# Phase 1 rework: placement semaphores for the rotated keys and queries, order of the sync engine's work, place of the last normalisation, and side of three constants

A Trainium2 kernel in raw Bass, reviewed for correctness before it was run.

## The reference

~~~python
import numpy as np
import jax
import jax.numpy as jnp
def _softmax(x, axis=-1):
    return jax.nn.softmax(x, axis=axis)
def _gelu(x):
    return jax.nn.gelu(x, approximate=True)
def _silu(x):
    return jax.nn.silu(x)
def _sigmoid(x):
    return jax.nn.sigmoid(x)
def _layernorm(x, axis=-1, eps=1e-05):
    m = jnp.mean(x, axis=axis, keepdims=True)
    v = jnp.var(x, axis=axis, keepdims=True)
    return (x - m) / jnp.sqrt(v + eps)
def _scatter_add(tgt, idx, src, axis=0):
    return tgt.at[idx].add(src)
def _segment_sum(src, seg, n):
    return jax.ops.segment_sum(src, seg, n)
kernel_name = 'mk_sandwich_d2_jaxref_r4_c20565'
def setup_inputs(seed: int=0):
    np.random.seed(seed)
    _w = jnp.asarray
    def _L0_attn_setup():
        import jax, jax.numpy as jnp
        import numpy as np
        import math
        B, T, D, H = (4, 512, 256, 16)
        HD = D // H
        ROPE_BASE = 10000.0
        def apply_rope(x):
            t, hd = (x.shape[2], x.shape[3])
            half = hd // 2
            theta = 1.0 / ROPE_BASE ** (jnp.arange(0, hd, 2, dtype=jnp.float32) / hd)
            pos = jnp.arange(1, t + 1, dtype=jnp.float32)
            ang = pos[:, None] * theta[None, :]
            ang = jnp.concatenate([ang, ang], axis=-1)
            sin, cos = (jnp.sin(ang), jnp.cos(ang))
            rot = jnp.concatenate([-x[..., half:], x[..., :half]], axis=-1)
            return x * cos[None, None, :, :] + rot * sin[None, None, :, :]
        key = jax.random.key(seed)
        ks = jax.random.split(key, 9)
        s = 1.0 / math.sqrt(D)
        return {'x': jax.random.normal(ks[0], (B, T, D), dtype=jnp.float32), 'Wq': jax.random.normal(ks[1], (D, D), dtype=jnp.float32) * s, 'bq': jax.random.normal(ks[2], (D,), dtype=jnp.float32) * 0.01, 'Wk': jax.random.normal(ks[3], (D, D), dtype=jnp.float32) * s, 'bk': jax.random.normal(ks[4], (D,), dtype=jnp.float32) * 0.01, 'Wv': jax.random.normal(ks[5], (D, D), dtype=jnp.float32) * s, 'bv': jax.random.normal(ks[6], (D,), dtype=jnp.float32) * 0.01, 'Wo': jax.random.normal(ks[7], (D, D), dtype=jnp.float32) * s, 'bo': jax.random.normal(ks[8], (D,), dtype=jnp.float32) * 0.01}
    _L0_attn_in = _L0_attn_setup()
    def _L0_ffn_setup():
        import jax, jax.numpy as jnp
        import numpy as np
        DIM = 256
        HIDDEN = 768
        SCALE = 1.0 / 127.0
        def _dequant(w_int, dtype):
            return w_int.astype(dtype) * jnp.asarray(SCALE, dtype)
        key = jax.random.key(seed)
        k_x, k_g, k_u, k_d = jax.random.split(key, 4)
        x = jax.random.normal(k_x, (4, 512, DIM), dtype=jnp.float32)
        w_gate = jax.random.randint(k_g, (HIDDEN, DIM), -127, 128, dtype=jnp.int32)
        w_up = jax.random.randint(k_u, (HIDDEN, DIM), -127, 128, dtype=jnp.int32)
        w_down = jax.random.randint(k_d, (DIM, HIDDEN), -127, 128, dtype=jnp.int32)
        return {'x': x, 'w_gate': w_gate, 'w_up': w_up, 'w_down': w_down}
    _L0_ffn_in = _L0_ffn_setup()
    def _L1_attn_setup():
        import jax, jax.numpy as jnp
        import numpy as np
        B, N, D = (2, 512, 256)
        H, DH = (16, 64)
        SOFTCLAMP = 50.0
        SCALE = DH ** (-0.5)
        key = jax.random.key(seed)
        ks = jax.random.split(key, 5)
        std = D ** (-0.5)
        return {'x': jax.random.normal(ks[0], (B, N, D), dtype=jnp.float32), 'Wq': jax.random.normal(ks[1], (H * DH, D), dtype=jnp.float32) * std, 'Wk': jax.random.normal(ks[2], (H * DH, D), dtype=jnp.float32) * std, 'Wv': jax.random.normal(ks[3], (H * DH, D), dtype=jnp.float32) * std, 'Wo': jax.random.normal(ks[4], (D, H * DH), dtype=jnp.float32) * std}
    _L1_attn_in = _L1_attn_setup()
    def _L1_ffn_setup():
        import jax, jax.numpy as jnp
        import numpy as np
        DIM = 256
        def _reference_tuple_inner(x, W_r, W_k, W_v, mu_r, mu_k):
            B, T, C = x.shape
            x_prev = jnp.concatenate([jnp.zeros((B, 1, C), x.dtype), x[:, :-1, :]], axis=1)
            xr = mu_r * x + (1.0 - mu_r) * x_prev
            xk = mu_k * x + (1.0 - mu_k) * x_prev
            r = jax.nn.sigmoid(jnp.einsum('btc,dc->btd', xr, W_r))
            k = jnp.einsum('btc,dc->btd', xk, W_k)
            k_act = jnp.square(jax.nn.relu(k))
            out = r * jnp.einsum('btc,dc->btd', k_act, W_v)
            new_state = x[:, -1, :]
            return (out, new_state)
        key = jax.random.key(seed)
        ks = jax.random.split(key, 6)
        B, T, C = (8, 512, DIM)
        x = jax.random.normal(ks[0], (B, T, C), dtype=jnp.float32)
        s = 1.0 / np.sqrt(C)
        W_r = jax.random.uniform(ks[1], (C, C), jnp.float32, -s, s)
        W_k = jax.random.uniform(ks[2], (C, C), jnp.float32, -s, s)
        W_v = jax.random.uniform(ks[3], (C, C), jnp.float32, -s, s)
        mu_r = jax.random.uniform(ks[4], (C,), jnp.float32)
        mu_k = jax.random.uniform(ks[5], (C,), jnp.float32)
        return {'x': x, 'W_r': W_r, 'W_k': W_k, 'W_v': W_v, 'mu_r': mu_r, 'mu_k': mu_k}
    _L1_ffn_in = _L1_ffn_setup()
    _d = {'L0_attn_x': _L0_attn_in['x'], 'L0_attn_Wq': _L0_attn_in['Wq'], 'L0_attn_bq': _L0_attn_in['bq'], 'L0_attn_Wk': _L0_attn_in['Wk'], 'L0_attn_bk': _L0_attn_in['bk'], 'L0_attn_Wv': _L0_attn_in['Wv'], 'L0_attn_bv': _L0_attn_in['bv'], 'L0_attn_Wo': _L0_attn_in['Wo'], 'L0_attn_bo': _L0_attn_in['bo'], 'L0_ffn_w_gate': _L0_ffn_in['w_gate'], 'L0_ffn_w_up': _L0_ffn_in['w_up'], 'L0_ffn_w_down': _L0_ffn_in['w_down'], 'L1_attn_Wq': _L1_attn_in['Wq'], 'L1_attn_Wk': _L1_attn_in['Wk'], 'L1_attn_Wv': _L1_attn_in['Wv'], 'L1_attn_Wo': _L1_attn_in['Wo'], 'L1_ffn_W_r': _L1_ffn_in['W_r'], 'L1_ffn_W_k': _L1_ffn_in['W_k'], 'L1_ffn_W_v': _L1_ffn_in['W_v'], 'L1_ffn_mu_r': _L1_ffn_in['mu_r'], 'L1_ffn_mu_k': _L1_ffn_in['mu_k']}
    _x0 = _d['L0_attn_x']
    _d['L0_attn_x'] = jax.random.normal(jax.random.fold_in(jax.random.key(seed), 1), (8, 512, 256), dtype=_x0.dtype)
    del _x0
    return _d
def reference(L0_attn_x, L0_attn_Wq, L0_attn_bq, L0_attn_Wk, L0_attn_bk, L0_attn_Wv, L0_attn_bv, L0_attn_Wo, L0_attn_bo, L0_ffn_w_gate, L0_ffn_w_up, L0_ffn_w_down, L1_attn_Wq, L1_attn_Wk, L1_attn_Wv, L1_attn_Wo, L1_ffn_W_r, L1_ffn_W_k, L1_ffn_W_v, L1_ffn_mu_r, L1_ffn_mu_k):
    def _L0_attn_ref(x, Wq, bq, Wk, bk, Wv, bv, Wo, bo):
        import jax, jax.numpy as jnp
        import numpy as np
        import math
        B, T, D, H = (4, 512, 256, 16)
        HD = D // H
        ROPE_BASE = 10000.0
        def apply_rope(x):
            t, hd = (x.shape[2], x.shape[3])
            half = hd // 2
            theta = 1.0 / ROPE_BASE ** (jnp.arange(0, hd, 2, dtype=jnp.float32) / hd)
            pos = jnp.arange(1, t + 1, dtype=jnp.float32)
            ang = pos[:, None] * theta[None, :]
            ang = jnp.concatenate([ang, ang], axis=-1)
            sin, cos = (jnp.sin(ang), jnp.cos(ang))
            rot = jnp.concatenate([-x[..., half:], x[..., :half]], axis=-1)
            return x * cos[None, None, :, :] + rot * sin[None, None, :, :]
        b, t, d = x.shape
        h, hd = (H, HD)
        q = x @ Wq.T + bq
        k = x @ Wk.T + bk
        v = x @ Wv.T + bv
        split = lambda z: z.reshape(b, t, h, hd).transpose(0, 2, 1, 3)
        q, k, v = (split(q), split(k), split(v))
        q = apply_rope(q)
        k = apply_rope(k)
        scale = math.sqrt(hd)
        att = jnp.einsum('bhqd,bhkd->bhqk', q, k) / scale
        mask = jnp.tril(jnp.ones((t, t), dtype=bool))
        att = jnp.where(mask[None, None, :, :], att, -jnp.inf)
        att = jax.nn.softmax(att, axis=-1)
        y = jnp.einsum('bhqk,bhkd->bhqd', att, v)
        y = y.transpose(0, 2, 1, 3).reshape(b, t, d)
        y = y @ Wo.T + bo
        return y
    def _L0_ffn_ref(x, w_gate, w_up, w_down):
        import jax, jax.numpy as jnp
        import numpy as np
        DIM = 256
        HIDDEN = 768
        SCALE = 1.0 / 127.0
        def _dequant(w_int, dtype):
            return w_int.astype(dtype) * jnp.asarray(SCALE, dtype)
        wg = _dequant(w_gate, x.dtype)
        wu = _dequant(w_up, x.dtype)
        wd = _dequant(w_down, x.dtype)
        gate = jnp.einsum('bsd,hd->bsh', x, wg)
        up = jnp.einsum('bsd,hd->bsh', x, wu)
        h = jax.nn.silu(gate) * up
        return jnp.einsum('bsh,dh->bsd', h, wd)
    def _L1_attn_ref(x, Wq, Wk, Wv, Wo):
        import jax, jax.numpy as jnp
        import numpy as np
        B, N, D = (2, 512, 256)
        H, DH = (16, 64)
        SOFTCLAMP = 50.0
        SCALE = DH ** (-0.5)
        b, n, _ = x.shape
        q = jnp.einsum('bnd,fd->bnf', x, Wq).reshape(b, n, H, DH).transpose(0, 2, 1, 3)
        k = jnp.einsum('bnd,fd->bnf', x, Wk).reshape(b, n, H, DH).transpose(0, 2, 1, 3)
        v = jnp.einsum('bnd,fd->bnf', x, Wv).reshape(b, n, H, DH).transpose(0, 2, 1, 3)
        sim = jnp.einsum('bhid,bhjd->bhij', q, k) * SCALE
        sim = SOFTCLAMP * jnp.tanh(sim / SOFTCLAMP)
        causal = jnp.tril(jnp.ones((n, n), dtype=bool))
        sim = jnp.where(causal, sim, jnp.finfo(sim.dtype).min)
        attn = jax.nn.softmax(sim, axis=-1)
        out = jnp.einsum('bhij,bhjd->bhid', attn, v)
        out = out.transpose(0, 2, 1, 3).reshape(b, n, H * DH)
        return jnp.einsum('bnf,df->bnd', out, Wo)
    def _L1_ffn_ref(x, W_r, W_k, W_v, mu_r, mu_k):
        import jax, jax.numpy as jnp
        import numpy as np
        DIM = 256
        def _reference_tuple_inner(x, W_r, W_k, W_v, mu_r, mu_k):
            B, T, C = x.shape
            x_prev = jnp.concatenate([jnp.zeros((B, 1, C), x.dtype), x[:, :-1, :]], axis=1)
            xr = mu_r * x + (1.0 - mu_r) * x_prev
            xk = mu_k * x + (1.0 - mu_k) * x_prev
            r = jax.nn.sigmoid(jnp.einsum('btc,dc->btd', xr, W_r))
            k = jnp.einsum('btc,dc->btd', xk, W_k)
            k_act = jnp.square(jax.nn.relu(k))
            out = r * jnp.einsum('btc,dc->btd', k_act, W_v)
            new_state = x[:, -1, :]
            return (out, new_state)
        return _reference_tuple_inner(x, W_r, W_k, W_v, mu_r, mu_k)[0]
    x = L0_attn_x
    x = x + _layernorm(_L0_attn_ref(_layernorm(x, axis=-1), L0_attn_Wq, L0_attn_bq, L0_attn_Wk, L0_attn_bk, L0_attn_Wv, L0_attn_bv, L0_attn_Wo, L0_attn_bo), axis=-1)
    x = x + _layernorm(_L0_ffn_ref(_layernorm(x, axis=-1), L0_ffn_w_gate, L0_ffn_w_up, L0_ffn_w_down), axis=-1)
    x = x + _layernorm(_L1_attn_ref(_layernorm(x, axis=-1), L1_attn_Wq, L1_attn_Wk, L1_attn_Wv, L1_attn_Wo), axis=-1)
    x = x + _layernorm(_L1_ffn_ref(_layernorm(x, axis=-1), L1_ffn_W_r, L1_ffn_W_k, L1_ffn_W_v, L1_ffn_mu_r, L1_ffn_mu_k), axis=-1)
    return x
_drawn_inputs = setup_inputs
def setup_inputs(seed=0):
    import zlib
    import numpy as np
    out = dict(_drawn_inputs(seed))
    spreads = {}
    factors = {'L0_attn_bq': 6.671, 'L0_attn_bk': 8.0}
    for name, (base, spread) in spreads.items():
        noise = np.random.default_rng([zlib.crc32(name.encode()), seed]).standard_normal(out[name].shape)
        drawn = base * np.exp(spread * noise) if base else spread * noise
        out[name] = jnp.asarray(drawn.astype(out[name].dtype))
    for name, factor in factors.items():
        out[name] = (out[name] * factor).astype(out[name].dtype)
    return out
~~~

## The kernel before

This version failed with a semaphore race:

~~~text
SemaphoreRace: Activation (I-1385) waits for semaphore $127 l0_placed >= 768, which can be met by SP (I-79) (incremented it to 16), SP (I-80) (incremented it to 32), SP (I-81) (incremented it to 48), SP (I-82) (incremented it to 64), SP (I-83) (incremented it to 80), SP (I-84) (incremented it to 96), SP (I-85) (incremented it to 112), SP (I-86) (incremented it to 128), SP (I-87) (incremented it to 144), SP (I-88) (incremented it to 160), SP (I-89) (incremented it to 176), SP (I-90) (incremented it to 192), SP (I-91) (incremented it to 208), SP (I-92) (incremented it to 224), SP (I-93) (incremented it to 240), SP (I-94) (incremented it to 256), SP (I-95) (incremented it to 272), SP (I-96) (incremented it to 288), SP (I-97) (incremented it to 304), SP (I-98) (incremented it to 320), SP (I-99) (incremented it to 336), SP (I-100) (incremented it to 352), SP (I-101) (incremented it to 368), SP (I-102) (incremented it to 384), SP (I-103) (incremented it to 400), SP (I-104) (incremented it to 416), SP (I-105) (incremented it to 432), SP (I-106) (incremented it to 448), SP (I-107) (incremented it to 464), SP (I-108) (incremented it to 480), SP (I-109) (incremented it to 496), SP (I-110) (incremented it to 512), SP (I-111) (incremented it to 528), SP (I-112) (incremented it to 544), SP (I [cut]
~~~

Parts that the change does not touch are left out, as marked.

~~~python
import numpy as np
import concourse.bass as bass
from concourse import mybir
from contextlib import ExitStack
F32 = mybir.dt.float32
F32R = mybir.dt.float32r
I32 = mybir.dt.int32
BF16 = mybir.dt.bfloat16
ALU = mybir.AluOpType
ACT = mybir.ActivationFunctionType
BATCH, T, D = 8, 512, 256
P = 128
NT = T // P
NC = D // P
EPS = 1e-5
BANK = 512
H0, HD0 = 16, 16
ROW0 = 64
KMAX = 3 * HD0
HID = 768
NM = HID // P
WSCALE = 1.0 / 127.0
# ... lines 23 to 25 left out
CLAMP = 50.0
PAIRS = 8
PSLOTS = 3
UNITS = 5
MASKED = -1.0e30
# ... lines 31 to 82 left out
PAIR_UNITS = ((0,), (3, 1), (2,))
MAX_UNITS = (((3, 0),), ((2, 0), (0, 3 * P)), ((1, 0),))
OFF0 = (0, 640, 1024, 512)
ROWS0 = 1280
SCORE_LAG = 8
ROPES = 4
HALF0 = HD0 // 2
SPAN = P + P // 2
PLACED = 16 * 8 * 3 * 2
VSTEP = HD0 + 1
VROW = H0 * VSTEP + 16
VONES = 256
# ... lines 95 to 100 left out
def mask_pair(pool, nc, probs, done):
    for part in (probs[:, :, 0:P], probs[:, 1:4:2, 384:512], probs[:, 4:5, 256:384]):
        n = part.shape[1]
        nc.gpsimd.affine_select(out=part, in_=part, compare_op=ALU.is_ge, fill=0.0, base=0,
                                pattern=[[0, n], [1, P]], channel_multiplier=-1).then_inc(done.sem, 1)
def mask_heads(nc, part, done):
    nc.gpsimd.affine_select(out=part, in_=part, compare_op=ALU.is_ge, fill=0.0, base=0,
                            pattern=[[0, part.shape[1]], [1, P]], channel_multiplier=-1).then_inc(done.sem, 1)
def program(nc, a):
    x_mid = nc.dram_tensor("x_mid", (BATCH, T, D), F32, kind="Internal").ap()
    tok = lambda ap, i: ap[i].rearrange("(t p) d -> p t d", p=P)
    with ExitStack() as ctx:
        psum = ctx.enter_context(nc.psum_tensor("psum", [P, 8, BANK], F32))
        banks = [psum[:, b, :] for b in range(8)]
        ident = ctx.enter_context(nc.sbuf_tensor("ident", [P, P], F32))
        expo = ctx.enter_context(nc.sbuf_tensor("expo", [P, NT], F32))
# ... lines 117 to 121 left out
class Weights:
    def __init__(self, nc, sem, plan, staging):
        self.nc, self.plan, self.staging, self.slots = nc, plan, staging, len(staging)
        self.loaded = [sem(f"w_loaded{n}") for n in range(self.slots)]
        self.high_done, self.low_done = sem("w_hi"), sem("w_lo")
    def raw(self, n):
        src, _, _, integer = self.plan[n]
        dst = self.staging[n % self.slots][:, :src.shape[1]]
        return dst.bitcast(I32) if integer else dst
    def load(self, sp, n):
        if n >= self.slots:
            sp.wait_ge(self.low_done, n - self.slots + 1)
        sp.dma_start(self.raw(n), self.plan[n][0]).then_inc(self.loaded[n % self.slots], 16)
    def high(self, act, n):
        act.wait_ge(self.loaded[n % self.slots], 16 * (n // self.slots + 1))
        self.nc.scalar.activation(self.plan[n][1], self.raw(n), ACT.Copy).then_inc(self.high_done, 1)
    def low(self, dve, n):
# ... lines 139 to 166 left out
        self.nc.gpsimd.tensor_tensor(self.rstd[:], self.veps[:], self.expo[:],
                                     ALU.pow).then_inc(self.rstd_ready.sem, 1)
    def apply(self, out, src, t):
        return self.nc.vector.tensor_scalar(out, src, self.mv[:, t, 0:1], self.rstd[:, t:t + 1],
                                            ALU.subtract, ALU.mult)
def product(nc, out, terms, chunks):
    todo = [(l, r, c) for c in range(chunks) for l, r in terms]
    for k, (l, r, c) in enumerate(todo):
        last = nc.tensor.matmul(out, l(c), r(c), start=(k == 0), stop=(k == len(todo) - 1))
    return last
def token_major(nc, out, x, w, t, cols, chunks):
    return product(nc, out, [(lambda c, p=p: p[:, c, t * P:(t + 1) * P], lambda c, q=q: q[:, c, cols])
                             for p, q in split_terms(*x, *w)], chunks)
def width_major(nc, out, x, w, cols, chunks):
    return product(nc, out, [(lambda c, q=q: q[:, c, cols], lambda c, p=p: p[:, c, :])
                             for p, q in split_terms(*x, *w)], chunks)
def phase1(nc, block, ctx, memory, a, x_mid, tok, banks, psum, ident, expo):
    def sb(name, shape, dt=F32):
        return memory.enter_context(nc.sbuf_tensor("l0_" + name, shape, dt))
    def sbr(name, shape, dt=F32):
        return memory.enter_context(nc.sbuf_tensor("l0_" + name, shape, dt, side="right"))
    def sem(name):
        return ctx.enter_context(nc.semaphore("l0_" + name))
    def sig(name, per):
        return Signal(sem(name), per)
    wqk = [sb("wqk" + s, [P, NC, ROPES * SPAN], F32R) for s in ("_hi", "_lo")]
    wv0 = [sb("wv0" + s, [P, NC, D], F32R) for s in ("_hi", "_lo")]
    wo = [sbr("wo" + s, [P, NC, D], F32R) for s in ("_hi", "_lo")]
    wgu = [sbr("wgu" + s, [P, NC, 2 * HID], F32R) for s in ("_hi", "_lo")]
    wd = [sbr("wd" + s, [P, NM, D], F32R) for s in ("_hi", "_lo")]
    b_rope = sb("b_rope", [P, 2 * ROPES])
    b_v = sb("b_v", [P, NC])
    b_o = sbr("b_o", [P, D])
    cos = sb("cos", [P, T])
    sin = sb("sin", [P, T])
    causal = sb("causal", [P, P], BF16)
    identb = sb("identb", [P, P], BF16)
    xin = sb("xin", [P, NT, D])
    xT = [sb("xT" + s, [P, NC, T], F32R) for s in ("_hi", "_lo")]
    straight = sb("straight", [P, 2, T])
    turned = sb("turned", [P, T])
    roped = [sb("roped" + s, [P, 2, T], F32R) for s in ("_hi", "_lo")]
    qT = sb("qT", [P, PAIRS, T], F32R)
    kT = sb("kT", [P, PAIRS, T], F32R)
    v0 = sb("v0", [P, NT, VROW])
    rowmax = sb("rowmax", [P, NT, H0])
    maxT = sb("maxT", [4, T], F32R)
    outT = sb("outT", [P, T])
    rden = sb("rden", [P, NT, 4])
    att = sbr("att", [P, NT, D])
    yT = [sbr("yT" + s, [P, NC, T], F32R) for s in ("_hi", "_lo")]
    xn = sbr("xn", [P, NT, D])
    x1 = sbr("x1", [P, NT, D])
    gated = sbr("gated", [P, 2, T])
    hid = gated
    pool_holder = sb("pool_holder", [P, PAIRS])
    dve_holder = sb("dve_holder", [P, len(banks)])
    act_holder = sb("act_holder", [P, len(banks)])
    norm_x = Norm(nc, sb, sig, expo, "x", 1)
    norm_f = Norm(nc, sbr, sig, expo, "f", 3)
    with nc.sbuf_tensor("l0_staging", [P, 2 * NM, T], F32, side="right") as raw:
        pass
    hT = [sbr("hT" + s, [P, NM, T], F32R) for s in ("_hi", "_lo")]
    slots = 2 * NM * T // HID
    staging = [raw[:].rearrange("p a b -> p (a b)")[:, s * HID:(s + 1) * HID] for s in range(slots)]
    probs = sb("probs", [P, PSLOTS, 2, ROWS0])
# ... lines 233 to 237 left out
    fill[3] = [("x1_norm",)]
    fill[4] = [("x1_T", 0), ("x1_T", 1)]
    for m in range(NM):
        fill[2 * m + 5] += [("gate", m)]
        fill[2 * m + 6] += [("gated", m), ("up", m)]
        fill[2 * m + 7] += [("hidden", m)]
        fill[2 * m + 8] += [("hidden_parts", m)]
    fill[12] += [("x_stats",)]
    fill[14] += [("x_norm",)]
    fill[16] += [("x_T", 0)]
    fill[17] += [("x_T", 1)]
    for u in range(ROPES):
        fill[18 + u] += [("rope", u)]
        fill[19 + u] += [("rope_sum", u)]
        fill[20 + u] += [("rope_hi", u), ("rope_lo", u)]
    score_units = [("score", p, u) for p in range(PAIRS) for u in range(len(PAIR_UNITS))]
    heads = []
    for p in range(PAIRS):
        for k in range(len(MAX_UNITS)):
            m = 3 * p + k
            heads += [("max", p, k)]
            heads += [("maxT", p // 2 - 1)] if k == 0 and p % 2 == 0 and p >= 2 else []
            heads += fill[m]
            heads += [("outT", p // 2 - 3)] if k == 0 and p % 2 == 0 and p >= 6 else []
            heads += [("pv", p // 2 - 2)] if k == 1 and p % 2 == 1 and p >= 5 else []
            heads += score_units[m - SCORE_LAG:m - SCORE_LAG + 1] if m >= SCORE_LAG else []
    rest = score_units[3 * PAIRS - SCORE_LAG:]
    heads += [("maxT", 3)] + rest[0:1] + [("down", 0), ("outT", 1)] + rest[1:2]
    heads += rest[2:3] + [("down", 1)] + rest[3:4] + [("pv", 2)] + rest[4:6] + [("down", 2), ("outT", 2)] + rest[6:8]
    heads += [("down", 3), ("x2_stats",), ("pv", 3), ("outT", 3)]
    loads = [("load", n) for n in range(2 * NC, 2 * NC + NC + 2 * NC + NM)]
    order = [("x2_norm",)]
    for n, piece in enumerate(heads):
        order += [piece] + loads[n // 2:n // 2 + 1] * (n % 2)
    order += [("loaded",)]
    ffn = {"att_T", "o", "o_stats", "o_norm", "x1_stats", "x1_norm", "x1_T", "gate", "up", "gated", "hidden", "hidden_parts",
           "down", "x2_stats", "x2_norm"}
    first = {"x_stats", "x_norm", "x_T", "rope", "rope_sum", "rope_hi", "rope_lo"}
    loading = {"load", "loaded"}
    attention = {name for name, *_ in order} - ffn - first - loading
    def run(pieces, stages):
        for name, *k in order:
            for names, i in stages:
                if name in names and name in pieces:
                    pieces[name](i, *k)
    def program(eng, pieces):
        run(pieces, [(first, 0)])
        run(pieces, [(first, 1), (attention, 0), (loading, 0)])
        with eng.Fori(1, BATCH - 1) as i:
            run(pieces, [(first, i + 1), (attention, i), (ffn, i - 1)])
        run(pieces, [(attention, BATCH - 1), (ffn, BATCH - 2)])
        tail_pieces[eng.engine] = pieces
    tail_pieces = {}
    d_uses = [piece for piece in order if piece[0] in ("x_T", "rope", "max", "pv", "outT")]
    s_names, e_names = [], []
    for name, *k in order:
        if name == "maxT":
            s_names.append(("maxT", *k))
        elif name == "score":
            s_names += [("score", *k, e) for e in range(2)]
        elif name == "v":
            s_names.append((name, *k))
        elif name in ("att_T", "x1_T", "o", "gate", "up"):
            e_names.append((name, *k))
        elif name == "down" and k[0] % 2 == 0:
            e_names.append(("down", k[0] // 2))
    su, eu = uses(s_names), uses(e_names)
    def present(j, use):
        return 0 <= j < BATCH and use[0] in attention or -1 <= j < BATCH - 1 and use[0] in first
    ring_d = Units([psum[:, 0:2, :], psum[:, 2:4, :]], d_uses, sem, "d", present, -1)
    ring_s = Ring(banks[4:6], sig("s_full", len(su)), sig("s_free", len(su)))
    ring_e = Ring(banks[6:8], sig("e_full", len(eu)), sig("e_free", len(eu)))
    assert all(len(u) % len(r.banks) == 0 for u, r in ((su, ring_s), (eu, ring_e)))
    x_loaded = sig("x_loaded", 16)
    res_loaded = sig("res_loaded", 16)
    x_stored = sig("x_stored", 16)
    xn_ready = sig("xn_ready", NT)
    xT_hi = sig("xT_hi", NT // 2)
    yn_ready = sig("yn_ready", NT)
    yT_hi = sig("yT_hi", 2 * NC)
    x1_ready = sig("x1_ready", 1)
    x2_ready = Signal(sem("x2_ready"), 1, before=1)
    straight_ready = sig("straight_ready", ROPES)
    rope_ready = sig("rope_ready", ROPES)
    rope_high = sig("rope_high", ROPES)
    rope_split = sig("rope_split", ROPES)
    placed = sig("placed", ROPES * PLACED)
    first_max = sig("first_max", PAIRS)
    max_placed = sig("max_placed", 64 * 4)
    masked = sig("masked", 3 * PAIRS)
    rden_ready = sig("rden_ready", 4)
    normed = sig("normed", NT + NT // 2)
    th_ready = sig("th_ready", NM)
    hid_hi = sig("hid_hi", NM)
    hid_split = sig("hid_split", NM)
    c_loaded = sem("c_loaded")
    consts = sem("consts")
    ones_placed = sem("ones_placed")
    plan = []
    for name, dst in (("wqk", wqk), ("wv0", wv0)):
        for c in range(NC):
            plan.append((a[name][c * P:(c + 1) * P, :], dst[0][:, c, :], dst[1][:, c, :], False))
    for c in range(NC):
        plan.append((a["wo"][c * P:(c + 1) * P, :], wo[0][:, c, :], wo[1][:, c, :], False))
    for c in range(NC):
        for g in range(2):
            cols = slice(g * HID, (g + 1) * HID)
            plan.append((a["wgu"][c * P:(c + 1) * P, cols], wgu[0][:, c, cols], wgu[1][:, c, cols], True))
    for m in range(NM):
        plan.append((a["wd"][m * P:(m + 1) * P, :], wd[0][:, m, :], wd[1][:, m, :], True))
    weights = Weights(nc, sem, plan, staging)
    @block.sync
    def _(sp):
        sp.dma_start(xin[:], tok(a["x"], 0)).then_inc(x_loaded.sem, 16)
        for n in range(weights.slots):
            weights.load(sp, n)
        sp.wait_ge(consts, 6)
        for which in (0, 1):
            for half in range(2):
                row = ROW0 * which + KMAX
                sp.dma_start(kT[row:row + 1, 4 * half:4 * half + 4, 0:VONES].bitcast(F32),
                             v0[0:1, :, 0:VONES]).then_inc(ones_placed, 16)
                sp.dma_start(kT[row:row + 1, 4 * half:4 * half + 4, VONES:T].bitcast(F32),
                             v0[0:1, :, 0:T - VONES]).then_inc(ones_placed, 16)
        for n in range(weights.slots, weights.slots + 2 * NC):
            weights.load(sp, n)
        def ready(i, u):
            split = rope_split.at(i, u + 1)
            if u % 2 or isinstance(i, int) and i == 0:
                return u, split, None
            return u, split, ring_s.arrived(i - 1, su["score", 4 * (u // 2) + 3, len(PAIR_UNITS) - 1, 1])
        def place(u, split, scored):
            if scored is not None:
                sp.wait_ge(ring_s.full.sem, scored)
            sp.wait_ge(rope_split.sem, split)
            hi, lo = roped
            dst, parts = ((kT, (hi, hi, lo)), (qT, (hi, lo, hi)))[u % 2]
            for j in range(8):
                for k, part in enumerate(parts):
                    for e in range(2):
                        row, feature = ROW0 * (j % 2) + k * HD0 + e * HALF0, e * P // 2 + j * HALF0
                        sp.dma_start(dst[row:row + HALF0, 4 * (u // 2) + j // 2, :].bitcast(F32),
                                     part[feature:feature + HALF0, u % 2, :].bitcast(F32)).then_inc(placed.sem, 16)
        def maxima(i, g):
            sp.wait_ge(ring_s.free.sem, ring_s.free.at(i, su["maxT", g] + 1))
            for j in range(4):
                row = ROW0 * (j % 2) + KMAX
                sp.dma_start(qT[row:row + 1, 2 * g + j // 2, :].bitcast(F32),
                             maxT[j:j + 1, :].bitcast(F32)).then_inc(max_placed.sem, 16)
        def next_x(i):
            ring_d.filled(sp, i, "x_T", NT // 2 - 1)
            sp.dma_start(xin[:], tok(a["x"], i + 2)).then_inc(x_loaded.sem, 16)
        def store(i):
            sp.wait_ge(x2_ready.sem, x2_ready.at(i, 1))
            sp.dma_start(tok(x_mid, i), x1[:]).then_inc(x_stored.sem, 16)
        def residual(i, first=False):
            if not first:
                sp.wait_ge(x_stored.sem, x_stored.at(i, 0))
            sp.dma_start(x1[:], tok(a["x"], i)).then_inc(res_loaded.sem, 16)
        def batch(i, ending=False, loading=()):
            late = [ready(i, u) for u in (2, 3)]
            early = [] if ending else [ready(i + 1, u) for u in (0, 1)]
            for unit in late:
                place(*unit)
            for n in loading:
                weights.load(sp, n)
            for g in range(2):
                maxima(i, g)
            for unit in early:
                place(*unit)
            for g in range(2, 4):
                maxima(i, g)
        for u in range(2):
            place(*ready(0, u))
        next_x(-1)
        batch(0, loading=range(weights.slots + 2 * NC, len(plan)))
        residual(0, first=True)
        next_x(0)
        with sp.Fori(1, BATCH - 2) as i:
            batch(i)
            store(i - 1)
            residual(i)
            next_x(i)
        batch(BATCH - 2)
        store(BATCH - 3)
        residual(BATCH - 2)
        batch(BATCH - 1, ending=True)
        store(BATCH - 2)
        residual(BATCH - 1)
        tail_pieces[sp.engine] = {"attended": lambda: ring_d.filled(sp, BATCH - 1, "outT", 3),
                                  "store": lambda: store(BATCH - 1),
                                  "stored": lambda: sp.wait_ge(x_stored.sem, x_stored.at(BATCH, 0))}
    @block.gpsimd
    def _(pool):
        nc.gpsimd.memset(ident[:], 0.0).then_inc(consts, 1)
        nc.gpsimd.memset(causal[:], 0.0).then_inc(consts, 1)
        nc.gpsimd.memset(identb[:], 0.0).then_inc(consts, 1)
        nc.gpsimd.memset(expo[:], -0.5).then_inc(consts, 1)
        nc.gpsimd.memset(v0[:], 1.0).then_inc(consts, 1)
        pool.wait_ge(consts, 5)
        for eye in (ident, identb):
            nc.gpsimd.affine_select(out=eye[:], in_=eye[:], compare_op=ALU.not_equal, fill=1.0, base=0,
                                    pattern=[[-1, P]], channel_multiplier=1).then_inc(consts, 1)
# ... lines 441 to 460 left out
            pool.wait_ge(hid_hi.sem, hid_hi.at(i, m + 1))
            nc.gpsimd.tensor_tensor(hT[1][:, m, :], hid[:, m % 2, :], hT[0][:, m, :].bitcast(F32),
                                    ALU.subtract).then_inc(hid_split.sem, 1)
        def x2(i):
            pool.wait_ge(normed.sem, normed.at(i, NT + NT // 2))
            pool.wait_ge(ring_e.free.sem, ring_e.free.at(i, eu["down", 1] + 1))
            nc.gpsimd.tensor_tensor(x1[:], x1[:], xn[:], ALU.add).then_inc(x2_ready.sem, 1)
        program(pool, {
            "x_stats": lambda i: norm_x.gpsimd(pool, i, 0), "rope_sum": rope_sum, "rope_lo": rope_low, "score": score,
            "o_stats": lambda i: norm_f.gpsimd(pool, i, 0), "x1_stats": lambda i: norm_f.gpsimd(pool, i, 1),
            "hidden_parts": hidden, "x2_stats": lambda i: norm_f.gpsimd(pool, i, 2), "x2_norm": x2})
        tail_pieces[pool.engine]["hidden_done"] = lambda: pool.wait_ge(hid_split.sem, hid_split.at(BATCH, 0))
    @block.scalar
    def _(act):
        act.dma_start(b_v[:], a["b_v"]).then_inc(c_loaded, 16)
        act.dma_start(b_rope[:], a["b_rope"]).then_inc(c_loaded, 16)
        act.dma_start(b_o[:], a["b_o"].partition_broadcast(P)).then_inc(c_loaded, 16)
        act.dma_start(cos[:], a["cos"]).then_inc(c_loaded, 16)
        act.dma_start(sin[:], a["sin"]).then_inc(c_loaded, 16)
        for n in range(2 * NC):
            weights.high(act, n)
        act.wait_ge(consts, 8)
        for b in range(len(ring_s.banks)):
            nc.scalar.activation(act_holder[:, b:b + 1], expo[:, 0:1], ACT.Copy).then_inc(ring_s.free.sem, 1)
        def x_T(i, b):
            ring_d.filled(act, i - 1, "x_T", b)
            nc.scalar.activation(xT[0][:, :, 2 * b * P:2 * (b + 1) * P], ring_d.unit("x_T", b)[:, :, 0:2 * P],
                                 ACT.Copy).then_inc(xT_hi.sem, 1)
        def rope_high_part(i, u):
            act.wait_ge(rope_ready.sem, rope_ready.at(i, u + 1))
            if u >= 2 or not isinstance(i, int) or i:
                act.wait_ge(placed.sem, placed.at(i, PLACED * (u - 1)))
            nc.scalar.activation(roped[0][:, u % 2, :], straight[:, u % 2, :], ACT.Copy).then_inc(rope_high.sem, 1)
        def v(i, b):
            n = su["v", b]
            act.wait_ge(ring_s.full.sem, ring_s.arrived(i, n))
            nc.scalar.activation(values[:, 2 * b:2 * b + 2, :, 0:HD0],
                                 ring_s.bank(n).rearrange("p (t h r) -> p t h r", t=2, r=HD0), ACT.Copy).then_inc(ring_s.free.sem, 1)
        def row_max(i, g):
            n = su["maxT", g]
            act.wait_ge(ring_s.full.sem, ring_s.arrived(i, n))
            if g or not isinstance(i, int) or i:
                act.wait_ge(max_placed.sem, max_placed.at(i, 64 * g))
            nc.scalar.activation(maxT[:], ring_s.bank(n)[0:4, :], ACT.Copy,
                                 scale=-1.0).then_inc(ring_s.free.sem, 1)
        def score(i, p, u):
            if u == 0 and p >= PSLOTS:
                ring_d.filled(act, i, "pv", (p - PSLOTS) // 2)
            c0, c1 = u * BANK, min((u + 1) * BANK, ROWS0)
            for e in range(2):
                n = su["score", p, u, e]
                act.wait_ge(ring_s.full.sem, ring_s.arrived(i, n))
                nc.scalar.activation(probs[:, p % PSLOTS, e, c0:c1], ring_s.bank(n)[:, 0:c1 - c0], ACT.Exp,
                                     scale=HD0 ** -0.5).then_inc(ring_s.free.sem, 1)
        def y_T(name):
            def high(i, c):
                n = eu[name, c]
                act.wait_ge(ring_e.full.sem, ring_e.arrived(i, n))
                if name == "att_T":
                    nc.scalar.activation(yT[0][:, c, :], ring_e.bank(n), ACT.Identity, bias=b_v[:, c:c + 1]).then_inc(yT_hi.sem, 1)
                else:
                    nc.scalar.activation(yT[0][:, c, :], ring_e.bank(n), ACT.Copy).then_inc(yT_hi.sem, 1)
            return high
# ... lines 524 to 537 left out
    def _(dve):
# ... lines 539 to 556 left out
        def rope(i, u):
# ... lines 558 to 560 left out
            nc.vector.scalar_tensor_tensor(out=straight[:, u % 2, :], in0=ring_d.unit("rope", u)[:, 0, :], scalar=b_rope[:, 2 * u:2 * u + 1],
                                           in1=cos[:], op0=ALU.add, op1=ALU.mult).then_inc(straight_ready.sem, 1)
            if u >= 1 or not isinstance(i, int) or i:
                dve.wait_ge(rope_ready.sem, rope_ready.at(i, u))
            ring_d.free(i - 1, nc.vector.scalar_tensor_tensor(out=turned[:], in0=ring_d.unit("rope", u)[:, 1, :],
                                                              scalar=b_rope[:, 2 * u + 1:2 * u + 2], in1=sin[:], op0=ALU.add, op1=ALU.mult), "rope", u)
        def row_max(i, a, k):
            ring_d.filled(dve, i, "max", a, k)
            for t, c0 in MAX_UNITS[k]:
                reduced = nc.vector.tensor_reduce(rowmax[:, t, 2 * a:2 * a + 2], ring_d.unit("max", a, k)[:, :, c0:c0 + (t + 1) * P],
                                                  mybir.AxisListType.X, ALU.max)
                if t == MAX_UNITS[k][-1][0]:
                    ring_d.free(i, reduced, "max", a, k)
                else:
                    reduced.then_inc(first_max.sem, 1)
        def pv(i, g):
# ... lines 577 to 586 left out
        def y_T(name):
            def low(i, c):
                n = eu[name, c]
                dve.wait_ge(yT_hi.sem, yT_hi.at(i, (0 if name == "att_T" else NC) + c + 1))
                if name == "att_T":
                    nc.vector.scalar_tensor_tensor(out=yT[1][:, c, :], in0=ring_e.bank(n), scalar=b_v[:, c:c + 1],
                                                   in1=yT[0][:, c, :].bitcast(F32), op0=ALU.add, op1=ALU.subtract).then_inc(ring_e.free.sem, 1)
                else:
                    nc.vector.tensor_tensor(yT[1][:, c, :], ring_e.bank(n), yT[0][:, c, :].bitcast(F32),
                                            ALU.subtract).then_inc(ring_e.free.sem, 1)
# ... lines 597 to 635 left out
        def x2_stats(i):
            dve.wait_ge(ring_e.full.sem, ring_e.arrived(i, eu["down", 1]))
            norm_f.statistics(dve, i, 2, half, EPS * unit * unit)
        def x2_norm(i):
            dve.wait_ge(norm_f.rstd_ready.sem, norm_f.rstd_ready.at(i, 3))
            for t in range(NT):
                norm_f.apply(xn[:, t, :], half(t), t).then_inc((normed, ring_e.free)[t % 2].sem, 1)
        program(dve, {
            "load": lambda i, n: weights.low(dve, n), "x_stats": x_stats, "x_norm": x_norm, "x_T": x_T, "rope": rope, "max": row_max, "pv": pv,
            "outT": out_T, "att_T": y_T("att_T"), "x1_T": y_T("x1_T"), "o": o, "o_stats": o_stats, "o_norm": o_norm,
            "x1_stats": x1_stats, "x1_norm": x1_norm, "gated": gate, "hidden": hidden,
            "x2_stats": x2_stats, "x2_norm": x2_norm})
    @block.tensor
    def _(pe):
        pe.wait_ge(consts, 8)
        pe.wait_ge(ones_placed, 128)
        pe.wait_ge(weights.low_done, 2 * NC)
        def x_T(i, b):
            ring_d.claim(pe, i - 1, "x_T", b)
            pe.wait_ge(xn_ready.sem, xn_ready.at(i, 2 * b + 2))
            for t in (2 * b, 2 * b + 1):
                for c in range(NC):
                    last = nc.tensor.transpose(ring_d.unit("x_T", b)[:, c, (t % 2) * P:(t % 2 + 1) * P], xin[:, t, c * P:(c + 1) * P], ident[:])
            ring_d.fill(i - 1, last, "x_T", b)
        def rope(i, u):
            if u == 0:
                ring_d.freed(pe, i - 1, "x_T", NT // 2 - 1)
            ring_d.claim(pe, i - 1, "rope", u)
            for k in range(2):
                cols = lambda w, c: w[:, c, u * SPAN + k * P // 2:u * SPAN + k * P // 2 + P]
                last = product(nc, ring_d.unit("rope", u)[:, k, :], [(lambda c, w=w: cols(w, c), lambda c, x=x: x[:, c, :])
                                                                    for x, w in split_terms(*xT, *wqk)], NC)
            ring_d.fill(i - 1, last, "rope", u)
        def v(i, b):
            n = su["v", b]
            pe.wait_ge(ring_s.free.sem, ring_s.claim(i, n))
            for t in (2 * b, 2 * b + 1):
                last = token_major(nc, ring_s.bank(n)[:, (t % 2) * D:(t % 2 + 1) * D], xT, wv0, t, slice(0, D), NC)
            last.then_inc(ring_s.full.sem, 1)
        def row_max(i, a, k):
            if a % 4 == 0 and k == 0:
                pe.wait_ge(placed.sem, placed.at(i, PLACED * (2 if a == 0 else 4)))
            ring_d.claim(pe, i, "max", a, k)
            unit = ring_d.unit("max", a, k)
            for t, c0 in MAX_UNITS[k]:
                for e in range(2):
                    rows = slice(ROW0 * e, ROW0 * e + KMAX)
                    nc.tensor.matmul(unit[:, e, c0:c0 + (t + 1) * P], qT[rows, a, t * P:(t + 1) * P],
                                     kT[rows, a, 0:(t + 1) * P], start=(c0 == 0), stop=False)
            for t, c0 in MAX_UNITS[k]:
                for e in range(2):
                    last = nc.tensor.matmul(unit[:, e, c0 + t * P:c0 + (t + 1) * P], identb[:], causal[:],
                                            start=False, stop=(t == MAX_UNITS[k][-1][0]))
            ring_d.fill(i, last, "max", a, k)
        def max_T(i, g):
            n = su["maxT", g]
            pe.wait_ge(ring_s.free.sem, ring_s.claim(i, n))
            pe.wait_ge(first_max.sem, first_max.at(i, 2 * g + 2))
            ring_d.freed(pe, i, "max", 2 * g + 1, len(MAX_UNITS) - 1)
            for t in range(NT):
                last = nc.tensor.transpose(ring_s.bank(n)[0:4, t * P:(t + 1) * P], rowmax[:, t, 4 * g:4 * g + 4], ident[:])
            last.then_inc(ring_s.full.sem, 1)
        def score(i, p, u):
            if u == 0:
                pe.wait_ge(max_placed.sem, max_placed.at(i, 64 * (p // 2 + 1)))
            units = [su["score", p, u, e] for e in range(2)]
            pe.wait_ge(ring_s.free.sem, ring_s.claim(i, units[1]))
            for kt in PAIR_UNITS[u]:
                c0 = OFF0[kt] - u * BANK
                for e, n in enumerate(units):
                    rows = slice(ROW0 * e, ROW0 * e + KMAX + 1)
                    last = nc.tensor.matmul(ring_s.bank(n)[:, c0:c0 + T - kt * P], kT[rows, p, kt * P:(kt + 1) * P],
                                            qT[rows, p, kt * P:T], start=True, stop=True)
# ... lines 709 to 728 left out
        def y_T(name, src):
            def transposes(i, c):
                n = eu[name, c]
                pe.wait_ge(ring_e.free.sem, ring_e.claim(i, n))
                if name == "att_T":
                    ring_d.freed(pe, i, "outT", 3)
                else:
                    pe.wait_ge(yn_ready.sem, yn_ready.at(i, NT))
                for t in range(NT):
# ... lines 738 to 747 left out
        def hidden_half(name, k):
            def products(i, m):
                n = eu[name, m]
                if name == "gate" and m == 0:
                    pe.wait_ge(ring_e.free.sem, ring_e.free.at(i, eu["x1_T", NC - 1] + 1))
                else:
                    pe.wait_ge(ring_e.free.sem, ring_e.claim(i, n))
                cols = slice(k * HID + m * P, k * HID + (m + 1) * P)
                width_major(nc, ring_e.bank(n), yT, wgu, cols, NC).then_inc(ring_e.full.sem, 1)
            return products
        def down(i, t):
# ... lines 759 to 764 left out
            if t % 2:
                last.then_inc(ring_e.full.sem, 1)
        program(pe, {"loaded": lambda i: pe.wait_ge(weights.low_done, len(plan)), "x_T": x_T, "rope": rope, "v": v,
                     "max": row_max, "maxT": max_T, "score": score, "pv": pv,
                     "outT": out_T, "att_T": y_T("att_T", att), "x1_T": y_T("x1_T", xn), "o": o, "gate": hidden_half("gate", 0),
                     "up": hidden_half("up", 1), "down": down})
    return [piece for piece in order if piece[0] in ffn], tail_pieces
def phase2(nc, block, ctx, memory, a, x_mid, tok, banks, ident, expo, tail):
    def sb(name, shape, dt=F32):
        return memory.enter_context(nc.sbuf_tensor("l1_" + name, shape, dt))
    def sbr(name, shape, dt=F32):
        return memory.enter_context(nc.sbuf_tensor("l1_" + name, shape, dt, side="right"))
    def sem(name):
        return ctx.enter_context(nc.semaphore("l1_" + name))
# ... lines 779 to 787 left out
    xT = [sb("xT" + s, [P, NC, T], F32R) for s in ("_hi", "_lo")]
    qs = sbr("qs", [P, 2, 2, T], F32R)
    ks = sbr("ks", [P, 2, 2, T], F32R)
    kl = sbr("kl", [P, 2, 2, T], F32R)
    v1 = sbr("v1", [P, NT, H1, HD1])
    ones = sb("ones", [P, HD1])
    probs = sb("probs", [P, 2, UNITS, BANK])
    keysum = sbr("keysum", [P, 2, 2, T - P])
    att = (sbr("att0", [P, T]), sb("att1", [P, T]))
    attT = [sbr("attT" + s, [P, 2, T], F32R) for s in ("_hi", "_lo")]
    xn = sbr("xn", [P, NT, D])
    x3 = sbr("x3", [P, NT, D])
    xs = sbr("xs", [P, NC, T + 1])
    dx = sbr("dx", [P, NC, T])
    mix = sbr("mix", [P, 2, T])
    mixk = [sbr("mixk" + s, [P, NC, T], F32R) for s in ("_hi", "_lo")]
    with ExitStack() as shared:
        mixr = [shared.enter_context(nc.sbuf_tensor("l1_mixr" + s, [P, NC, T], F32R, side="right")) for s in ("_hi", "_lo")]
    kact = [sbr("kact" + s, [P, NC, T], F32R) for s in ("_hi", "_lo")]
    sig_r = sbr("sig_r", [P, NT, D])
    relu = dx
    pool_holder = sb("pool_holder", [P, NP1])
# ... lines 810 to 821 left out
    for step in range(1, NP1 + 1):
        scores = [("score", step - 1, u) for u in range(UNITS)]
        projected = [("q", step), ("k", step)] if step < NP1 else []
        order += scores[0:2] + projected[0:1] + scores[2:4]
        order += [("kact", step - 7)] if step >= 7 else []
        order += [("att", step - 3)] if step >= 3 else []
        order += [("o", step - 4)] if step >= 4 else []
        order += early.get(step, [])
        order += projected[1:2] + (values[6:7] if step == 1 else []) + scores[4:5]
        order += fill.get(step, [])
        order += [("den", step - 2)] if step >= 2 else []
        order += [("pv", step - 2)] if step >= 2 else []
        order += [("out", 0)] if step == NP1 else []
    order += [("att", NP1 - 2), ("out", 1), ("x_T", 0), ("x_T", 1), ("x_T", 2), ("o", NP1 - 3), ("x_T", 3)]
    order += [("x4_stats",), ("x4_norm",)]
# ... lines 837 to 878 left out
    def counted(j, *use):
# ... lines 880 to 883 left out
        for it, name in following:
            if name == "none" or isinstance(it, int) and name in {0: mixing, BATCH: attention}.get(it, ()):
                count += 1
            else:
                break
        return count
# ... lines 890 to 995 left out
    def _(act):
# ... lines 997 to 1019 left out
        def score(i, p, u):
# ... lines 1021 to 1026 left out
            if u >= UNITS - 2:
                part = probs[:, p % 2, 0:3, :] if u == UNITS - 2 else probs[:, p % 2, 3:5, :]
                act.wait_ge(ring_s.free.sem, ring_s.free.at(i, su["score", p, 2 if u == UNITS - 2 else u] + 1))
                nc.scalar.activation(part, part, ACT.Exp, scale=CLAMP).then_inc(exped.sem, 1)
        def att_high(i, p):
            act.wait_ge(ring_d.free.sem, ring_d.free.at(i, du["pv", p] + 1))
# ... lines 1033 to 1163 left out
    def _(pe):
# ... lines 1165 to 1212 left out
        def den(i, p):
# ... lines 1214 to 1216 left out
            for cols in (slice(0, P), slice(P, T)):
                for e in range(2):
                    weights = keysum[:, p % 2, e, :] if cols.start else probs[:, p % 2, unit_cols(e, 0)[0], cols]
                    last = nc.tensor.matmul(ring_d.bank(n)[64 * e:64 * e + 64, cols], ones[:], weights,
                                            start=True, stop=True, tile_position=(0, 64 * e))
# ... lines 1222 to 1262 left out
def turns(w):
    w = w.reshape(w.shape[0], 8, 2, HALF0).transpose(0, 2, 1, 3).reshape(w.shape[0], P)
    return np.concatenate([w, w[:, :P // 2]], axis=1)
def kernel(**inputs):
# ... lines 1267 to 1270 left out
    angle = np.arange(1, T + 1, dtype=np.float32)[:, None] * theta[None, :]
    cos, sin = np.cos(angle), np.sin(angle)
    arrays = {
        "x": x["L0_attn_x"],
        "wqk": np.concatenate([turns(w.T[:, c * P:(c + 1) * P]) for c in range(NC) for w in (x["L0_attn_Wk"], x["L0_attn_Wq"])], axis=1),
        "wv0": x["L0_attn_Wv"].T,
        "b_rope": np.stack([turns(b[None, c * P:(c + 1) * P])[0, k * P // 2:k * P // 2 + P]
                            for c in range(NC) for b in (x["L0_attn_bk"], x["L0_attn_bq"]) for k in range(2)], axis=1),
        "b_v": x["L0_attn_bv"].reshape(NC, P).T,
        "wo": x["L0_attn_Wo"].T, "b_o": x["L0_attn_bo"],
        "cos": np.tile(cos.T, (16, 1)), "sin": np.concatenate([np.tile(-sin.T, (8, 1)), np.tile(sin.T, (8, 1))]),
# ... lines 1282 to 1288 left out
    a = {k[3:]: nc.dram_tensor(k, v.shape, mybir.dt.from_np(v.dtype), kind="ExternalInput").ap() for k, v in arrays.items()}
    a["out"] = nc.dram_tensor("out_x", (BATCH, T, D), F32, kind="ExternalOutput").ap()
# ... lines 1291 to 1293 left out
~~~

## The change

The copies that place rotated keys and rotated queries get a semaphore each, so that a wait names exactly the copies whose source buffer is about to be reused. The sync engine sends row maxima 0 to 2 before it places the next batch's first two rope units, because the scores of pairs 4 and 5 need maximum 2 in the same trip. The final normalisation of a batch moves to the end of the piece order, behind the statistics that feed it. `b_v`, `cos` and `sin` move to the right side of SBUF, where the tensors of the feed-forward tail live.

~~~diff
--- before.py
+++ after.py
@@ -194,12 +194,12 @@
     wo = [sbr("wo" + s, [P, NC, D], F32R) for s in ("_hi", "_lo")]
     wgu = [sbr("wgu" + s, [P, NC, 2 * HID], F32R) for s in ("_hi", "_lo")]
     wd = [sbr("wd" + s, [P, NM, D], F32R) for s in ("_hi", "_lo")]
     b_rope = sb("b_rope", [P, 2 * ROPES])
-    b_v = sb("b_v", [P, NC])
+    b_v = sbr("b_v", [P, NC])
     b_o = sbr("b_o", [P, D])
-    cos = sb("cos", [P, T])
-    sin = sb("sin", [P, T])
+    cos = sbr("cos", [P, T])
+    sin = sbr("sin", [P, T])
     causal = sb("causal", [P, P], BF16)
     identb = sb("identb", [P, P], BF16)
     xin = sb("xin", [P, NT, D])
     xT = [sb("xT" + s, [P, NC, T], F32R) for s in ("_hi", "_lo")]
@@ -265,12 +265,12 @@
     heads += [("maxT", 3)] + rest[0:1] + [("down", 0), ("outT", 1)] + rest[1:2]
     heads += rest[2:3] + [("down", 1)] + rest[3:4] + [("pv", 2)] + rest[4:6] + [("down", 2), ("outT", 2)] + rest[6:8]
     heads += [("down", 3), ("x2_stats",), ("pv", 3), ("outT", 3)]
     loads = [("load", n) for n in range(2 * NC, 2 * NC + NC + 2 * NC + NM)]
-    order = [("x2_norm",)]
+    order = []
     for n, piece in enumerate(heads):
         order += [piece] + loads[n // 2:n // 2 + 1] * (n % 2)
-    order += [("loaded",)]
+    order += [("x2_norm",), ("loaded",)]
     ffn = {"att_T", "o", "o_stats", "o_norm", "x1_stats", "x1_norm", "x1_T", "gate", "up", "gated", "hidden", "hidden_parts",
            "down", "x2_stats", "x2_norm"}
     first = {"x_stats", "x_norm", "x_T", "rope", "rope_sum", "rope_hi", "rope_lo"}
     loading = {"load", "loaded"}
@@ -320,9 +320,9 @@
     straight_ready = sig("straight_ready", ROPES)
     rope_ready = sig("rope_ready", ROPES)
     rope_high = sig("rope_high", ROPES)
     rope_split = sig("rope_split", ROPES)
-    placed = sig("placed", ROPES * PLACED)
+    placed = [sig("placed_" + which, ROPES // 2 * PLACED) for which in ("k", "q")]
     first_max = sig("first_max", PAIRS)
     max_placed = sig("max_placed", 64 * 4)
     masked = sig("masked", 3 * PAIRS)
     rden_ready = sig("rden_ready", 4)
@@ -376,9 +376,9 @@
                 for k, part in enumerate(parts):
                     for e in range(2):
                         row, feature = ROW0 * (j % 2) + k * HD0 + e * HALF0, e * P // 2 + j * HALF0
                         sp.dma_start(dst[row:row + HALF0, 4 * (u // 2) + j // 2, :].bitcast(F32),
-                                     part[feature:feature + HALF0, u % 2, :].bitcast(F32)).then_inc(placed.sem, 16)
+                                     part[feature:feature + HALF0, u % 2, :].bitcast(F32)).then_inc(placed[u % 2].sem, 16)
         def maxima(i, g):
             sp.wait_ge(ring_s.free.sem, ring_s.free.at(i, su["maxT", g] + 1))
             for j in range(4):
                 row = ROW0 * (j % 2) + KMAX
@@ -400,14 +400,13 @@
             for unit in late:
                 place(*unit)
             for n in loading:
                 weights.load(sp, n)
-            for g in range(2):
+            for g in range(3):
                 maxima(i, g)
             for unit in early:
                 place(*unit)
-            for g in range(2, 4):
-                maxima(i, g)
+            maxima(i, 3)
         for u in range(2):
             place(*ready(0, u))
         next_x(-1)
         batch(0, loading=range(weights.slots + 2 * NC, len(plan)))
@@ -488,9 +487,9 @@
                                  ACT.Copy).then_inc(xT_hi.sem, 1)
         def rope_high_part(i, u):
             act.wait_ge(rope_ready.sem, rope_ready.at(i, u + 1))
             if u >= 2 or not isinstance(i, int) or i:
-                act.wait_ge(placed.sem, placed.at(i, PLACED * (u - 1)))
+                act.wait_ge(placed[u % 2].sem, placed[u % 2].at(i, PLACED * (u // 2)))
             nc.scalar.activation(roped[0][:, u % 2, :], straight[:, u % 2, :], ACT.Copy).then_inc(rope_high.sem, 1)
         def v(i, b):
             n = su["v", b]
             act.wait_ge(ring_s.full.sem, ring_s.arrived(i, n))
@@ -673,9 +672,10 @@
                 last = token_major(nc, ring_s.bank(n)[:, (t % 2) * D:(t % 2 + 1) * D], xT, wv0, t, slice(0, D), NC)
             last.then_inc(ring_s.full.sem, 1)
         def row_max(i, a, k):
             if a % 4 == 0 and k == 0:
-                pe.wait_ge(placed.sem, placed.at(i, PLACED * (2 if a == 0 else 4)))
+                for which in placed:
+                    pe.wait_ge(which.sem, which.at(i, PLACED * (a // 4 + 1)))
             ring_d.claim(pe, i, "max", a, k)
             unit = ring_d.unit("max", a, k)
             for t, c0 in MAX_UNITS[k]:
                 for e in range(2):
~~~

## The check

The check is the build for the chip, then a run in the instruction-level simulator with its race detector on. The run must end, and the outputs must be finite and agree with the reference within bounds. The ways it can end:

A. it passes
B. a data race: two accesses to the same memory (SBUF, PSUM or DRAM) that nothing orders, a PSUM bank conflict among them
C. a semaphore race: a wait that different increments can meet, or an increment or clear that is not ordered with a wait and can change what the wait sees
D. deadlock or hang: instructions wait on each other for ever, whether the build finds the cycle, the simulator stops, or the run times out
E. NaN or inf turns up in an output or on the way
F. wrong values: finite, but they differ from the reference by more than the check allows
G. a read of memory that was never written or still holds another tile's data, or an access out of bounds
H. the build refuses the kernel: no space, an operand or instruction that the hardware rules do not allow, or a check of the builder such as low-precision accumulation
I. the chip stops the program with an error

## The review, before the run

**Placement semaphores.** One unit issues 8·3·2 = 48 DMAs of 16, so `PLACED` = 768. The old race arose because keys (unit 0) and queries (unit 1) were in flight on one semaphore. The Trainium skill's DMA page warns that a wait can then be filled by the later transfer's early completions.

Units 0 and 2 now count on `placed[0]`, units 1 and 3 on `placed[1]`, 1536 per batch each.
- ScalarE at u=2 waits for 1536i+768 on the key semaphore. Unit 2's DMAs wait for `rope_split.at(i, 3)`, which needs `rope_high` of u=2, which follows that wait. Only unit 0 can meet it.
- At u=0 the wait is 1536i. Unit 0's DMAs of batch i come after it by the same chain. The query side is identical.
- TensorE waits for 768 on both at a=0 and 1536 on both at a=4. Unit 2 cannot have incremented before unit 0 has landed in full.
- The largest count is 12288, below the old 24576.

**WAR on `kT` and `qT`.** `place` for even u waits for the last score of pair 3 or pair 7 of the previous batch. The odd unit follows on the same issuing engine. Safe.

**Order on the sync engine.** With `SCORE_LAG` 8, score (4,0) stands at m=20 and needs `max_placed` 192, that is maxima 2. The maxT 2 piece stands at m=18. `for g in range(3)` sends it before the early units, which wait for rope_lo 0 and 1 at m=20 and m=21. The old order put maxima 2 behind rope_lo 1, which likely follows GpSimd's mask of score (4,0), a cycle.

Maxima 3 follows the early units. Nothing those units wait for depends on it, and rope_hi 2 and 3 at m=22 and m=23 need only the early units. Overwriting the `qT` maximum rows of pairs 4 and 5 is covered by the late unit's wait for score (7,2) of the previous batch.

**`max_placed`.** Each group is 4·16 = 64. ScalarE waits for 64g before rewriting `maxT`, so two groups are never in flight together. Safe.

**x2_norm.** It waits for `rstd_ready.at(i, 3)`, and the third statistic of batch i comes from x2_stats near the end of the order. At the front it would have blocked VectorE; at the end it is consistent. GpSimd's `x2` needs `normed.at(i, 6)`, made of 4 earlier increments and 2 from x2_norm, plus the release of the second down bank at t=3. The sync engine's `store(i-1)` follows maxima 3 in trip i and can be met at the end of that trip.

**Least trusted place.** `x2_ready = Signal(sem("x2_ready"), 1, before=1)` is unchanged. If `before` counts earlier increments, `store(0)` waits for 2, and one increment must happen before the first `x2`. `pool_holder` suggests a priming write like ScalarE's `act_holder`, but the line is not visible. Without it, the sync engine never gets past `store(0)`.

**SBUF sides.** The total stays the same; by my sum phase 1 uses about 212.3 KB of the about 208 KiB that the skill's SBUF page leaves usable. The right side grows by 4104 bytes. `b_v` is read by att_T, which also runs in the tail beside phase 2, so the right side suits it. `cos` and `sin` are dead by then. The left part of phase 2, roughly 113 KB by estimate, should stay below the start of the right side near 117 KB. Its weight declarations are hidden, so an overlap with `hT` in the tail cannot be excluded.

**Weights.** There are 8 staging slots and 16 loads. Loads 12 to 15 wait for `low_done` 5 to 8, which VectorE reaches early in trip 0. No cycle.

**Numerics.** `turns` orders features as half·64 + head·8 + r, and `place` reads `e * P // 2 + j * HALF0`. The sign of `sin` matches the rotation. Key parts (hi, hi, lo) against query parts (hi, lo, hi) give the three products. Correct.

The loop trips and the tail lie beyond the point where the previous run stopped, which leaves some risk of an unseen ordering fault.

Chances: A 0.53, B 0.14, C 0.07, D 0.14, E 0.01, F 0.05, G 0.02, H 0.03, I 0.01.

Forecast: A

## The result

The version passed the check. It also gave the right result on a Trainium2 chip.

## Why

**Placement counts.** The earlier run stopped at this point. The printed message is cut within unit 0's 48 copies; by the code, unit 1's copies could count towards ScalarE's wait for `l0_placed >= 768` too. Unit 0 and unit 1 each issue 8·3·2 = 48 DMAs of 16, so each adds 768. `place` for unit 1 waits for its own `rope_split` count and not for unit 0's copies to land, so 96 transfers could be in flight on one semaphore.

By the Trainium skill's page "DMA: Bandwidth & Descriptors", a transfer with eight outer rows uses at most eight engines and posts the other eight increments at once. Then 96 transfers post 96·8 = 768 before any data need land, which is exactly the threshold (worked out, not run).

Now `.then_inc(placed[u % 2].sem, 16)` gives keys and queries one count each.
- ScalarE's wait at u=2 asks the key semaphore for 1536i + 768. Unit 2's copies need `rope_split.at(i, 3)`, and that needs the `rope_high` which stands behind this same wait. Only unit 0 can meet it.
- The waits at u=3, and at u=0 and u=1 of the next batch, close the same way.
- TensorE waits on both semaphores, for 768 at pair 0 and 1536 at pair 4.

Waiting only on the key semaphore there would have let the max products read half-placed rows (not run).

**Order on the sync engine.** On ScalarE, `("score", 4, 0)` stands at m=20 and `("rope_hi", 1)` at m=21. On TensorE, score (4,0) waits for `max_placed` 64·3 = 192, which includes maxima 2. On the sync engine, `for g in range(3)` now puts maxima 2 ahead of the early units, and their second unit needs rope_hi 1.

In the earlier order the sync engine would have stood at that early unit, with maxima 2 behind it in its code. It would have waited for ScalarE's rope_hi 1. ScalarE would have stood earlier in its order, at score (4,0), waiting for TensorE, and TensorE for maxima 2. That is a cycle (not run; the race stopped that version first).

The split point is also tight on the other side. maxT 3 follows rope_hi 2 and 3 (m=22, 23) on ScalarE, and those wait for the early units' copies. Sending maxima 3 before the early units would close a cycle too (not run).

**The place of `x2_norm`.** In each loop trip, ffn pieces run for batch i−1, `x2_stats` included. `x2_norm` waits for `norm_f.rstd_ready.at(i, 3)`, which needs that third statistic. In the earlier order VectorE would have met the wait at the head of the trip, with its own `x2_stats` behind it in the same trip (not run). At the end of `order` the statistics come first. `store(i - 1)` stands after maxima 3 on the sync engine, so no score of that trip depends on it.

**Reuse of `kT`, `qT` and the maximum row.** An even unit waits for the last score of pair 3 or pair 7 of the batch before, and the odd unit follows on the same issuing engine. Maxima 2 and 3 follow the late unit's wait for score (7,2).

**Not settled.** How `Signal(..., before=1)` makes `store(0)` reachable, and how the right side is laid out against phase 2, lie in lines left out. The pass shows that both hold, not why. No run isolates the move of `b_v`, `cos` and `sin`.

## On a chip

A simulator pass leaves open the real completion order of the many small DMAs; by the same DMA page, a transfer's engines finish independently and only the full count means the data has landed. Here every placement wait asks for the full count of its unit, by the code, and the version also gave the right result on a Trainium2 chip. How its margin against the reference on the chip compares with the simulator's is not shown.

## The review in hindsight

The forecast A was right. Two steps carried it. One was "Only unit 0 can meet it", a count of which increments can reach each wait. The other was the trace of the sync engine against the piece order: "score (4,0) stands at m=20 and needs `max_placed` 192".

One argument was right in its conclusion but wrong in a link that it took from unseen code. The review closed the cycle in the old order through "GpSimd's mask of score (4,0)", whose lines are left out, but GpSimd's `score` masks only at `u == len(PAIR_UNITS) - 1`: for pair 4 that is score (4,2) at m=22, after rope_lo 1 at m=21. ScalarE's own order closes it with its `score` and `rope_high_part` in print: score (4,0) at m=20 precedes rope_hi 1 at m=21. ScalarE's table of pieces and GpSimd's `rope_low`, which links rope_hi to `rope_split`, are still left out.

The least trusted place, `x2_ready` with `before=1`, proved harmless. The review rightly said that the deciding line was not visible. Its doubt over the SBUF sides rested on estimates, and the run does not show how near the limit the layout comes.

## What to carry to other kernels

When two groups of DMAs can be in flight together and a wait is meant for only one of them, give each its own semaphore, and for every wait list the increments that can happen before it is passed; only the group meant may be able to meet it. When work is reordered on an engine that issues in order, write down, for each item moved, the piece it waits for and the piece that waits for it, by position in every engine's order. A correct split point can be bounded on both sides, so check moving an item earlier as well as later.
